# A change to a kernel

A Trainium2 kernel in raw Bass. Each change is traced through the code before it is run; then its result is given, and at the end why.

## The inputs

From the reference program:

~~~python
kernel_name = 'mk_macaron_d1_jaxref_r4_01f609'
_drawn_inputs = setup_inputs
def setup_inputs(seed: int=0):
    np.random.seed(seed)
    _w = jnp.asarray
    def _L0_attn_setup():
        import jax, jax.numpy as jnp
        import numpy as np
        HEAD_NUM = 16
        NEG_BIG = 1000000.0
        key = jax.random.key(seed)
        ks = jax.random.split(key, 5)
        E = 256
        B, S = (1, 1024)
        x = jax.random.normal(ks[0], (B, S, E), dtype=jnp.float32)
        W1 = jax.random.normal(ks[1], (E, 3 * E), dtype=jnp.float32) * (1.0 / np.sqrt(E))
        b1 = jax.random.normal(ks[2], (3 * E,), dtype=jnp.float32) * 0.02
        Wp = jax.random.normal(ks[3], (E, E), dtype=jnp.float32) * (1.0 / np.sqrt(E))
        bp = jax.random.normal(ks[4], (E,), dtype=jnp.float32) * 0.02
        return {'x': x, 'W1': W1, 'b1': b1, 'Wp': Wp, 'bp': bp}
    _L0_attn_in = _L0_attn_setup()
    def _L0_ffn_setup():
        import jax, jax.numpy as jnp
        import numpy as np
        NUM_EXPERTS = 8
        EXPERT_CAPACITY = 2.0
        key = jax.random.key(seed)
        k1, k2, k3, k4 = jax.random.split(key, 4)
        B, T, C, H, E = (4, 1024, 256, 1024, NUM_EXPERTS)
        x = jax.random.normal(k1, (B, T, C), jnp.float32)
        gate_w = jax.random.normal(k2, (C, E), jnp.float32) * 0.02
        w1 = jax.random.normal(k3, (E, C, H), jnp.float32) * 0.02
        w2 = jax.random.normal(k4, (E, H, C), jnp.float32) * 0.02
        return {'x': x, 'gate_w': gate_w, 'w1': w1, 'w2': w2}
    _L0_ffn_in = _L0_ffn_setup()
    _d = {'L0_attn_x': _L0_attn_in['x'], 'L0_attn_W1': _L0_attn_in['W1'], 'L0_attn_b1': _L0_attn_in['b1'], 'L0_attn_Wp': _L0_attn_in['Wp'], 'L0_attn_bp': _L0_attn_in['bp'], 'L0_ffn_gate_w': _L0_ffn_in['gate_w'], 'L0_ffn_w1': _L0_ffn_in['w1'], 'L0_ffn_w2': _L0_ffn_in['w2']}
    _x0 = _d['L0_attn_x']
    _d['L0_attn_x'] = jax.random.normal(jax.random.fold_in(jax.random.key(seed), 1), (4, 1024, 256), dtype=_x0.dtype)
    del _x0
    return _d
def setup_inputs(seed=0):
    import zlib
    import numpy as np
    out = dict(_drawn_inputs(seed))
    spreads = {}
    factors = {'L0_attn_bp': 2.937}
    for name, (base, spread) in spreads.items():
        noise = np.random.default_rng([zlib.crc32(name.encode()), seed]).standard_normal(out[name].shape)
        drawn = base * np.exp(spread * noise) if base else spread * noise
        out[name] = jnp.asarray(drawn.astype(out[name].dtype))
    for name, factor in factors.items():
        out[name] = (out[name] * factor).astype(out[name].dtype)
    return out
~~~

## The kernel

This version passes the check below. Parts that the changes do not touch are left out, as marked.

~~~python
from contextlib import ExitStack
import concourse.bass as bass
from concourse import mybir
ALU = mybir.AluOpType
ACT = mybir.ActivationFunctionType
AX = mybir.AxisListType
F32 = mybir.dt.float32
F32R = mybir.dt.float32r
BF16 = mybir.dt.bfloat16
F16 = mybir.dt.float16
I32 = mybir.dt.int32
U32 = mybir.dt.uint32
P = 128
BANK = 512
LN_EPS = 1e-5
PROB_BITS = 30
ds = bass.ds
class Shapes:
    def __init__(self, x, gate_w, w1):
        self.B, self.T, self.C = x.shape
        self.E = gate_w.shape[1]
        self.H = w1.shape[2]
# ... lines 23 to 34 left out
    def __init__(self, sem, depth):
        self.sem, self.depth = sem, depth
    def start(self, eng):
        eng.sem_inc(self.sem, self.depth)
    def wait_free(self, eng, k):
        eng.wait_ge(self.sem, k + 1)
    def emptied(self, ins):
        ins.then_inc(self.sem, 1)
    def wait_emptied(self, eng, k):
        eng.wait_ge(self.sem, k + 1 + self.depth)
class Chain:
    def __init__(self, eng, sem, base=0):
        self.eng, self.sem, self.base, self.n = eng, sem, base, 0
    def did(self, ins):
        ins.then_inc(self.sem, 1)
        self.n += 1
    def settle(self):
        self.eng.wait_ge(self.sem, self.base + self.n)
# ... lines 53 to 56 left out
class Moments:
    DVE_STEPS = 3
# ... lines 59 to 67 left out
class Gate(Moments):
    DVE_STEPS = Moments.DVE_STEPS + 4
    def __init__(self, s, sb, sem, turn, score, tag, xT=None):
        super().__init__(s, sb, sem, tag)
        self.turn, self.score = turn, score
        self.row = sb(f"row{tag}", [P, s.TT, s.ROW], F32)
        self.xT = xT if xT is not None else sb(f"xT{tag}", [P, s.KC, s.T], F32)[:]
        self.top = sb(f"top{tag}", [P, s.TT], F32)
        self.sub = sb(f"sub{tag}", [P, s.TT, s.E], F32)
        self.ex = sb(f"ex{tag}", [P, s.TT, s.E], F32)
        self.tot = sb(f"tot{tag}", [P, s.TT], F32)
        self.inv = sb(f"inv{tag}", [P, s.TT], F32)
# ... lines 80 to 90 left out
        last = dve.bn_stats(g.stats[:, t, :], x[:, t, :])
# ... lines 92 to 94 left out
        last = dve.bn_aggr(g.mv[:, t, :], g.stats[:, t, :])
# ... lines 96 to 98 left out
def gate_rstd(g, pool, b, power):
    pool.wait_ge(g.var_ready, b + 1)
    pool.tensor_tensor(g.rstd[:], g.ve[:], power[:], ALU.pow).then_inc(g.rstd_ready, 1)
# ... lines 102 to 106 left out
        last = dve.tensor_scalar(g.row[:, t, 0:s.C], x[:, t, :], g.mv[:, t, 0:1], g.rstd[:, t:t + 1],
                                 ALU.subtract, ALU.mult)
# ... lines 109 to 134 left out
def gate_exp(g, act, b):
    act.wait_ge(g.sub_ready, b + 1)
    act.activation(g.ex[:], g.sub[:], ACT.Exp).then_inc(g.ex_ready, 1)
def gate_softmax_front(g, dve, chain, b):
    s = g.s
# ... lines 140 to 144 left out
def gate_softmax_back(g, dve, chain, b, prob):
    s = g.s
    dve.wait_ge(g.ex_ready, b + 1)
    chain.did(dve.tensor_reduce(g.tot[:], g.ex[:], AX.X, ALU.add))
    chain.settle()
    chain.did(dve.reciprocal(g.inv[:], g.tot[:]))
    chain.settle()
    chain.did(dve.tensor_tensor(g.row[:, :, s.C:s.ROW], g.ex[:],
                                g.inv[:].unsqueeze(2).to_broadcast([P, s.TT, s.E]), ALU.mult))
    chain.settle()
# ... lines 155 to 165 left out
def norm_block(nc, s, c, x, table, acc, prob):
    with ExitStack() as ctx:
        sb = lambda n, sh, d: ctx.enter_context(nc.sbuf_tensor(n, sh, d))
        sem = c.sem
        turn = ctx.enter_context(nc.psum_tensor("turn_n", [P, 2, BANK], F32))
        score = ctx.enter_context(nc.psum_tensor("score_n", [P, s.TT, s.E], F32))
# ... lines 172 to 177 left out
        def _(sp):
            gate_start(g, sp)
            sp.dma_start(xin[:], xv[0]).then_inc(x_loaded, 16)
            sp.dma_start(c.gate[:], c.gate_w.rearrange("(k p) e -> p k e", p=P)).then_inc(c.gate_in, 16)
            sp.dma_start(acc, x.rearrange("b t c -> (b t) c")).then_inc(acc_init, 16)
            with sp.Fori(0, s.B - 1) as b:
                sp.wait_ge(g.row_ready, b + 1)
                sp.dma_start(xin[:], xv[b + 1]).then_inc(x_loaded, 16)
                gate_table(g, sp, b, table)
            gate_table(g, sp, s.B - 1, table)
            sp.wait_ge(acc_init, 16)
            sp.wait_ge(g.table_out, 16 * (s.B + 1))
        @block.gpsimd
        def _(pool):
            make_constants(nc, c, s, pool)
            with pool.Fori(0, s.B) as b:
                gate_rstd(g, pool, b, c.power)
        @block.tensor
        def _(pe):
            pe.wait_ge(c.made, c.MADE)
            pe.wait_ge(c.gate_in, 16)
            with pe.Fori(0, s.B) as b:
                gate_turn(g, pe, b, c.ident)
                gate_score(g, pe, b, c.gate)
        @block.scalar
        def _(act):
            with act.Fori(0, s.B) as b:
                gate_copy(g, act, b)
                gate_exp(g, act, b)
        @block.vector
        def _(dve):
            dve.wait_ge(c.made, c.MADE)
            convert_constants(nc, c, dve)
            with dve.Fori(0, s.B) as b:
                chain = Chain(dve, g.dve, b * g.DVE_STEPS)
                dve.wait_ge(x_loaded, 16 * (b + 1))
                gate_stats(g, dve, chain, xin)
                gate_rows(g, dve, b, xin)
                gate_softmax_front(g, dve, chain, b)
                gate_softmax_back(g, dve, chain, b, prob)
                assert chain.n == g.DVE_STEPS
class Constants:
    def __init__(self, nc, ctx, s, gate_w):
        sb = lambda n, sh, d: ctx.enter_context(nc.sbuf_tensor(n, sh, d))
        self.sem = lambda n: ctx.enter_context(nc.semaphore(n))
# ... lines 223 to 244 left out
    MADE = 10
# ... lines 246 to 273 left out
def route_block(nc, s, c, prob, index, tag):
    B, E, TT, BE = s.B, s.E, s.TT, s.BE
    with ExitStack() as ctx:
        sb = lambda n, sh, d: ctx.enter_context(nc.sbuf_tensor(n + tag, sh, d))
        ps = lambda n, sh: ctx.enter_context(nc.psum_tensor(n + tag, sh, F32))
        sem = lambda n: c.sem(n + tag)
# ... lines 280 to 296 left out
        def spread(v):
            return v.rearrange("p (b e) -> p b e", b=B).unsqueeze(2).to_broadcast([P, B, TT, E])
# ... lines 299 to 302 left out
        def running(pe, mask):
            for t in range(TT):
                for before in range(t):
                    pe.matmul(run[:, t, :], c.ones[:], mask[:, :, before, :], start=(before == 0), stop=False)
                last = pe.matmul(run[:, t, :], c.upto[:], mask[:, :, t, :], start=(t == 0), stop=True)
            return last
        block = ctx.enter_context(nc.Block())
# ... lines 310 to 359 left out
        def _(pe):
            hot_ring.start(pe)
            with pe.Fori(0, PROB_BITS) as k:
                pe.wait_ge(tried, k + 1)
                totals(pe, over).then_inc(counted, 1)
            pe.wait_ge(tried, PROB_BITS + 1)
            totals(pe, over)
            running(pe, equal).then_inc(counted, 1)
            pe.wait_ge(tried, PROB_BITS + 2)
            running(pe, fits).then_inc(counted, 1)
            with pe.Fori(0, E) as e:
                for b in range(B):
                    pe.wait_ge(hot_ready, e * B + b + 1)
                    for h in range(s.SH):
                        for t in range(TT):
                            last = pe.matmul(lists[:, ds(e * s.ST + b * s.SH + h, 1)],
                                             hot[:, b % 2, t, h * P:(h + 1) * P], c.tok[:, t:t + 1],
                                             start=(t == 0), stop=(t == TT - 1))
                    hot_ring.emptied(last)
def experts_block(nc, s, c, w1, w2, table, acc, index, tag):
    J, KC, Q, U, C, H = s.J, s.KC, s.Q, s.U, s.C, s.H
    W = Q * P
    WP = KC * H // J
    FIRST, LOOP = 2, 4
    LOOPS = (U - 2 * FIRST) // LOOP
    with ExitStack() as ctx:
        sb = lambda n, sh, d: ctx.enter_context(nc.sbuf_tensor(n + tag, sh, d))
        ps = lambda n, sh: ctx.enter_context(nc.psum_tensor(n + tag, sh, F32))
        sem = lambda n: c.sem(n + tag)
# ... lines 389 to 414 left out
        def dma_total(u, k):
            return 8 * Q * (u - k % 2) + 16 * Q
        def added_total(u, k):
            return dma_total(u, k) + 16 * Q
        def splits(u, k):
            return (J // 2) * (u - k % 2) + J
        def expert(u, k):
            return u // 2 if isinstance(u, int) else (u - k % 2) // 2
# ... lines 423 to 436 left out
        def known(u):
            return isinstance(u, int)
        def at_least(u, least):
            return u >= least if isinstance(u, int) else least <= FIRST
        def before(u, end):
            return u < end if isinstance(u, int) else True
        block = ctx.enter_context(nc.Block())
        @block.sync
        def _(sp):
            w1_v = w1.rearrange("e (k p) h -> e p k h", p=P)
            w2_v = w2.rearrange("e (j p) n -> e p j n", p=P)
            sp.dma_start(w1_in[:], w1_v[0]).then_inc(w1_loaded, 16)
            sp.dma_start(w2_in[:], w2_v[0]).then_inc(w2_loaded, 16)
            with sp.Fori(0, s.E - 1) as e:
                sp.wait_ge(w1_ready, J * (e + 1))
                sp.dma_start(w1_in[:], w1_v[e + 1]).then_inc(w1_loaded, 16)
                sp.wait_ge(w2_ready, J * (e + 1))
                sp.dma_start(w2_in[:], w2_v[e + 1]).then_inc(w2_loaded, 16)
        @block.gpsimd
        def _(pool):
            down_ring.start(pool)
            act_ring.start(pool)
            up_ring.start(pool)
            turn_ring.start(pool)
            def gather(u, k, reused=True):
                if at_least(u, 2):
                    pool.wait_ge(added[k % 2], added_total(u - 4, k))
                pool.tensor_copy(lists[:, k % 4, :], index[:, ds(u * Q, Q)]).then_inc(list_ready, 1)
                if reused:
                    pool.wait_ge(turned, KC * (u - 1))
                    pool.wait_ge(gained, u - 1)
                hold(pool, list_ready, u + 1)
                for q in range(Q):
                    pool.indirect_dma_start(rows[:, k % 2, q, :], None, table,
                                            bass.IndirectOffsetOnAxis(lists[:, k % 4, q:q + 1], 0)
                                            ).then_inc(gathered[k % 2], 16)
            def add(u, k):
                pool.wait_ge(added[k % 2], added_total(u - 2, k))
                for q in range(Q):
                    hold(pool, down_ring.sem, Q * u + q + 1 + down_ring.depth)
                    pool.indirect_dma_start(acc, bass.IndirectOffsetOnAxis(lists[:, k % 4, q:q + 1], 0),
                                            y[:, k % 2, q, :], None, compute_op=ALU.add
                                            ).then_inc(added[k % 2], 16)
            def body(u, k):
                if before(u, U - 2):
                    gather(u + 2, (k + 2) % LOOP)
                if at_least(u, 1):
                    add(u - 1, (k - 1) % LOOP)
            for k in range(2):
                pool.dma_start(y[:, k, 0, :], acc[0:P, :]).then_inc(added[k], 16 * Q)
                gather(k, k, reused=False)
            steps(pool, body)
            add(U - 1, (U - 1) % LOOP)
            for k in range(2):
                pool.wait_ge(added[k], added_total(U - 2 + k, k))
        @block.tensor
        def _(pe):
            def turn_rows(u, k):
                pe.wait_ge(gathered[k % 2], dma_total(u, k))
                for kc in range(KC):
                    turn_ring.wait_free(pe, KC * u + kc)
                    for q in range(Q):
                        last = pe.transpose(turn[:, kc, q * P:(q + 1) * P],
                                            rows[:, k % 2, q, kc * P:(kc + 1) * P], c.ident[:])
                    last.then_inc(turned, 1)
            def multiply_up(u, k):
                b, eb = k % 2, k // 2
                turn_ring.wait_emptied(pe, KC * u + KC - 1)
                pe.wait_ge(w1_ready, splits(u, k))
                for j in range(J):
                    up_ring.wait_free(pe, J * u + j)
                    terms = [(w, x, kc) for kc in range(KC)
                             for w, x in ((w1_hi, xT_hi), (w1_hi, xT_lo), (w1_lo, xT_hi))]
                    for n, (w, x, kc) in enumerate(terms):
                        last = pe.matmul(up[:, j % 4, :], w[:, eb, kc, j * P:(j + 1) * P], x[:, b, kc, :],
                                         start=(n == 0), stop=(n == len(terms) - 1))
                    last.then_inc(up_done, 1)
            def multiply_down(u, k):
                b, eb = k % 2, k // 2
                act_ring.wait_emptied(pe, J * u + J - 1)
                pe.wait_ge(w2_ready, splits(u, k))
                for q in range(Q):
                    down_ring.wait_free(pe, Q * u + q)
                    terms = [(h, w, j) for j in range(J)
                             for h, w in ((h_hi, w2_hi), (h_hi, w2_lo), (h_lo, w2_hi))]
                    for n, (h, w, j) in enumerate(terms):
                        last = pe.matmul(down[:, q % 2, 0:C], h[:, b, j, q * P:(q + 1) * P], w[:, eb, j, :],
                                         start=(n == 0), stop=(n == len(terms) - 1))
                    last.then_inc(down_done, 1)
            def body(u, k):
                if before(u, U - 1):
                    turn_rows(u + 1, (k + 1) % LOOP)
                multiply_up(u, k)
                if at_least(u, 1):
                    multiply_down(u - 1, (k - 1) % LOOP)
            turn_rows(0, 0)
            steps(pe, body)
            multiply_down(U - 1, (U - 1) % LOOP)
        @block.scalar
        def _(act):
            def rows_hi(u, k, reused=True):
                if reused:
                    act.wait_ge(up_done, J * (u - 1))
                for kc in range(KC):
                    act.wait_ge(turned, KC * u + kc + 1)
                    act.activation(xT_hi[:, k % 2, kc, :], turn[:, kc, :], ACT.Copy).then_inc(xs_hi_ready, 1)
            def w1_piece(e, eb, j):
                act.wait_ge(w1_loaded, 16 * (e + 1))
                whole, hi, _ = piece(w1_in, w1_hi, w1_lo, eb, j)
                act.activation(hi, whole, ACT.Copy).then_inc(w1_hi_ready, 1)
            def w2_piece(e, eb, j):
                act.wait_ge(w2_loaded, 16 * (e + 1))
                whole, hi, _ = piece(w2_in, w2_hi, w2_lo, eb, j)
                act.activation(hi, whole, ACT.Copy).then_inc(w2_hi_ready, 1)
            def body(u, k):
                if before(u, U - 1):
                    rows_hi(u + 1, (k + 1) % LOOP, reused=at_least(u, 1))
                for j in range(J):
                    act.wait_ge(up_done, J * u + j + 1)
                    act_ring.wait_free(act, J * u + j)
                    up_ring.emptied(act.activation(act_f[:, j % 2, :], up[:, j % 4, :], ACT.Gelu))
                    if before(u, U - 2):
                        e = expert(u, k) + 1
                        if k % 2 == 0:
                            w1_piece(e, (k // 2 + 1) % 2, j)
                        else:
                            if j == 0 and at_least(u, 2):
                                act.wait_ge(down_done, Q * (u - 1))
                            w2_piece(e, (k // 2 + 1) % 2, j)
            for j in range(J):
                w1_piece(0, 0, j)
            for j in range(J):
                w2_piece(0, 0, j)
            rows_hi(0, 0, reused=False)
            steps(act, body)
        @block.vector
        def _(dve):
            def rows_lo(u, k, reused=True):
                for kc in range(KC):
                    dve.wait_ge(xs_hi_ready, KC * u + kc + 1)
                    turn_ring.emptied(dve.tensor_tensor(xT_lo[:, k % 2, kc, :], turn[:, kc, :],
                                                        xT_hi[:, k % 2, kc, :].bitcast(F32), ALU.subtract))
                dve.wait_ge(gathered[k % 2], dma_total(u, k))
                if reused:
                    down_ring.wait_emptied(dve, Q * (u - 3) - 1)
                dve.tensor_scalar(gain[:, k, :], rows[:, k % 2, :, ds(C + expert(u, k), 1)].rearrange("p q a -> p (q a)"),
                                  0.5, None, ALU.mult).then_inc(gained, 1)
            def w1_piece(e, eb, j):
                dve.wait_ge(w1_hi_ready, J * e + j + 1)
                whole, hi, lo = piece(w1_in, w1_hi, w1_lo, eb, j)
                dve.tensor_tensor(lo, whole, hi.bitcast(F32), ALU.subtract).then_inc(w1_ready, 1)
            def w2_piece(e, eb, j):
                dve.wait_ge(w2_hi_ready, J * e + j + 1)
                whole, hi, lo = piece(w2_in, w2_hi, w2_lo, eb, j)
                dve.tensor_tensor(lo, whole, hi.bitcast(F32), ALU.subtract).then_inc(w2_ready, 1)
            def scale(u, k):
                dve.wait_ge(gained, u + 1)
                dve.wait_ge(added[k % 2], added_total(u - 2, k))
                for q in range(Q):
                    dve.wait_ge(down_done, Q * u + q + 1)
                    down_ring.emptied(dve.tensor_scalar(y[:, k % 2, q, :], down[:, q % 2, 0:C],
                                                        gain[:, k, q:q + 1], None, ALU.mult))
            def body(u, k):
                if before(u, U - 1):
                    rows_lo(u + 1, (k + 1) % LOOP, reused=not (known(u) and u < 3))
                for j in range(J):
                    if j == 0 and not (known(u) and u < 2):
                        dve.wait_ge(down_done, Q * (u - 1))
                    up_ring.wait_emptied(dve, J * u + j)
                    dve.tensor_copy(h_hi[:, k % 2, j, :], act_f[:, j % 2, :]).then_inc(h_hi_ready, 1)
                    if before(u, U - 2):
                        e = expert(u, k) + 1
                        (w1_piece if k % 2 == 0 else w2_piece)(e, (k // 2 + 1) % 2, j)
                    dve.wait_ge(h_hi_ready, J * u + j + 1)
                    act_ring.emptied(dve.tensor_tensor(h_lo[:, k % 2, j, :], act_f[:, j % 2, :],
                                                       h_hi[:, k % 2, j, :].bitcast(F32), ALU.subtract))
                if at_least(u, 1):
                    scale(u - 1, (k - 1) % LOOP)
            for j in range(J):
                w1_piece(0, 0, j)
            for j in range(J):
                w2_piece(0, 0, j)
            rows_lo(0, 0, reused=False)
            steps(dve, body)
            scale(U - 1, (U - 1) % LOOP)
class Slots:
    def __init__(self, ring, filled, order, b):
        assert len(order) % ring.depth == 0, len(order)
        self.ring, self.filled, self.order, self.base = ring, filled, order, b * len(order)
    def fill(self, pe, what):
        k = self.order.index(what)
        self.ring.wait_free(pe, self.base + k)
        return k % self.ring.depth
    def take(self, eng, what):
        k = self.order.index(what)
        eng.wait_ge(self.filled, self.base + k + 1)
        return k % self.ring.depth
    def wait_emptied(self, eng, what):
        self.ring.wait_emptied(eng, self.base + self.order.index(what))
def attention_block(nc, s, c, x1, W1, b1, Wp, bp, x2, table, prob):
    B, T, C, TT, KC = s.B, s.T, s.C, s.TT, s.KC
    NH, G, D = 16, 4, 16
    HG = NH // G
    PART = 3 * D
    ROWS = 4 * D
    STACKING = 2 * 4 * G * 16
    VW = D + 1
    HALF = BANK
    HT = HALF // P
    SCALE = 1.0 / D ** 0.5
    NS = 3
    SETS = [(half, kt) for half in range(2) for kt in range(HT * (half + 1))]
    N = len(SETS)
    MAXES = [(h, qt, k0, min(k0 + BANK, (qt + 1) * P))
             for h in range(G) for qt in range(TT) for k0 in range(0, (qt + 1) * P, BANK)]
    PER_SET = 5
    def maxes(i):
        return MAXES[PER_SET * i:PER_SET * (i + 1)]
    def end_of(half):
        return HT - 1 if half == 0 else N - 1
    def steps():
        for hg in range(HG):
            for i in range(N):
                yield hg, i, ((hg - 1, 1) if i == 2 and hg else (hg, 0) if i == HT + 2 else None)
    TURNS = [(ch, half) for ch in range(KC) for half in range(2)]
    A_ORDER = [("x", n) for n in TURNS]
    for hg in range(HG):
        A_ORDER += [("qk", hg, half) for half in range(2)]
        if hg == 0:
            A_ORDER += [("v", t) for t in range(TT)]
    A_ORDER += [("max", 0) + m for m in MAXES] + [("top", 0)]
    for hg, i, out in steps():
        if hg + 1 < HG:
            A_ORDER += [("max", hg + 1) + m for m in maxes(i)]
            if i == N - 2:
                A_ORDER += [("top", hg + 1)]
        if out:
            A_ORDER += [("out", out)]
    A_ORDER += [("out", (HG - 1, 1))] + [("att", n) for n in TURNS] + [("proj", t) for t in range(TT)] + [("score",)]
    B_ORDER = [(hg, i, h) for hg in range(HG) for i in range(N) for h in range(G)]
    O_ORDER = [("out", (hg, half)) for hg in range(HG) for half in range(2)] + [("row", n) for n in TURNS]
    with ExitStack() as ctx:
        sb = lambda n, sh, d: ctx.enter_context(nc.sbuf_tensor(n + "_a", sh, d))
        ps = lambda n, sh: ctx.enter_context(nc.psum_tensor(n + "_a", sh, F32))
        sem = lambda n: c.sem(n + "_a")
        bankA, bankB, bankO = ps("bankA", [P, 3, BANK]), ps("bankB", [P, 3, BANK]), ps("bankO", [P, 2, BANK])
        gsb = lambda n, sh, d: ctx.enter_context(nc.sbuf_tensor(n, sh, d))
        m1 = Moments(s, gsb, c.sem, "_x1")
        xin = sb("xin", [P, TT, C], F32)
        att = sb("att", [P, TT, C], F32)
        xT_hi, xT_lo = sb("aT_hi", [P, KC, T], F32R), sb("aT_lo", [P, KC, T], F32R)
        wqk_hi, wqk_lo = (sb(n, [P, KC, HG, P], F32R) for n in ("wqk_hi", "wqk_lo"))
        wv_hi, wv_lo = (sb(n, [P, KC, NH, D], F32R) for n in ("wv_hi", "wv_lo"))
        wp_hi, wp_lo = (sb(n, [P, KC, C], F32R) for n in ("wp_hi", "wp_lo"))
        bqk = sb("bqk", [P, HG], F32)
        bv = sb("bv", [P, NH, D], F32)
        bo = sb("bo", [P, C], F32)
        qk_hi, qk_lo = (sb(n, [P, 2, T], F32R) for n in ("qk_hi", "qk_lo"))
        sq, sk = (sb(n, [ROWS + 1, NS, G, T], F32R) for n in ("sq", "sk"))
        val = sb("val", [P, TT, NH * VW + 16], F32)
        ex = sb("expo", [P, 2, G, BANK], F32)
        g = Gate(s, gsb, c.sem, None, None, "_a", xT=ex[:, 0].rearrange("p (k h) q -> p k (h q)", k=KC))
        oT = sb("oT", [P, T], F32)
        tops = sb("tops", [P, G, TT, 2], F32)
        ntop = sb("ntop", [P, G * TT], F32)
        ntopT = sb("ntopT", [G * TT, P], F32R)
        inv = sb("invs", [P, 2, HT, G], F32)
        A_filled, B_filled, O_filled = sem("A_filled"), sem("B_filled"), sem("O_filled")
        ringA, ringB, ringO = Ring(sem("A_free"), 3), Ring(sem("B_free"), 3), Ring(sem("O_free"), 2)
        w_loaded, w_hi_ready, w_ready, b_loaded, ones_in, filled = (
            sem(n) for n in ("w_loaded", "w_hi_ready", "w_ready", "b_loaded", "ones_in", "filled"))
        x_loaded, an_ready, hi_ready = (sem(n) for n in ("x_loaded", "an_ready", "hi_ready"))
        stacked, top_in = [sem(f"stacked{k}") for k in range(NS)], [sem(f"top_in{k}") for k in range(NS)]
        ntop_ready, masked, ex_used = (sem(n) for n in ("ntop_ready", "masked", "ex_used"))
        att_dve, att_ready, pool_steps, biased, x2_ready, x2_out = (
            sem(n) for n in ("att_dve", "att_ready", "pool_steps", "biased", "x2_ready", "x2_out"))
        HI_PER = 2 * len(TURNS) + 2 * HG
        DIAG = 2 * HT
        def slots(b):
            return (Slots(ringA, A_filled, A_ORDER, b), Slots(ringB, B_filled, B_ORDER, b),
                    Slots(ringO, O_filled, O_ORDER, b))
        def turns(hg, b):
            return b * len(range(hg % NS, HG, NS)) + hg // NS + 1
        def cols(i):
            half, kt = SETS[i]
            return max(kt - HT * half, 0) * P
        def crosses(i):
            half, kt = SETS[i]
            return kt + 1 if kt >= HT * half else 0
        flat = g.row[:].rearrange("p t r -> p (t r)")
        W1_in = flat[:, 0:KC * PART * NH].rearrange("p (k h r) -> p k h r", k=KC, r=PART)
        Wp_in = flat[:, KC * PART * NH:KC * (PART * NH + C)].rearrange("p (k n) -> p k n", k=KC)
        SPLITS = [(W1_in[:, k, :, 0:2 * D], *(w[:, k].rearrange("p a (g r) -> p (a g) r", g=G) for w in (wqk_hi, wqk_lo)))
                  for k in range(KC)]
        SPLITS += [(W1_in[:, k, :, 2 * D:PART], wv_hi[:, k], wv_lo[:, k]) for k in range(KC)]
        SPLITS += [(Wp_in[:, k], wp_hi[:, k], wp_lo[:, k]) for k in range(KC)]
        block = ctx.enter_context(nc.Block())
        @block.sync
        def _(sp):
            for r in (ringA, ringB, ringO):
                r.start(sp)
            sp.sem_inc(g.table_out, 16)
            sp.sem_inc(x2_out, 16)
            x1_v = x1.rearrange("(b t p) c -> b p t c", b=B, p=P)
            x2_v = x2.rearrange("(b t p) c -> b p t c", b=B, p=P)
            sp.dma_start(xin[:], x1_v[0]).then_inc(x_loaded, 16)
            sp.dma_start(W1_in.rearrange("p k h r -> p k (h r)"), W1.rearrange("(k p) n -> p k n", p=P)).then_inc(w_loaded, 16)
            sp.dma_start(Wp_in, Wp.rearrange("(k p) n -> p k n", p=P)).then_inc(w_loaded, 16)
            with nc.allow_non_contiguous_dma(reason="biases, a few hundred bytes each"):
                for h in range(NH):
                    sp.dma_start(bqk[32 * (h % G):32 * (h % G) + 2 * D, h // G:h // G + 1],
                                 b1[PART * h:PART * h + 2 * D].unsqueeze(1)).then_inc(b_loaded, 16)
                sp.dma_start(bv[:], b1.rearrange("(h r) -> h r", h=NH)[:, 2 * D:PART].unsqueeze(0).to_broadcast([P, NH, D])
                             ).then_inc(b_loaded, 16)
                sp.dma_start(bo[:], bp.unsqueeze(0).to_broadcast([P, C])).then_inc(b_loaded, 16)
            sp.wait_ge(filled, 1)
            for k in range(NS):
                sp.dma_start(sk[ROWS:ROWS + 1, k, :, :].bitcast(F32), ex[0:1].rearrange("p a (m g) q -> p (a m) (g q)", g=2)).then_inc(ones_in, 16)
            def stack(hg, b, A):
                k, q = hg % NS, hg % 2
                A.wait_emptied(sp, ("qk", hg, 1))
                if hg >= NS:
                    sp.wait_ge(ex_used, N * (HG * b + hg - NS + 1))
                for h in range(G):
                    lo, mid, up = 32 * h, 32 * h + D, 32 * h + 2 * D
                    for n, part in enumerate((qk_hi, qk_lo, qk_hi, qk_lo)):
                        sp.dma_start(sq[n * D:(n + 1) * D, k, h, :].bitcast(F32), part[lo:mid, q, :].bitcast(F32)).then_inc(stacked[k], 16)
                    for n, part in enumerate((qk_hi, qk_hi, qk_lo, qk_lo)):
                        sp.dma_start(sk[n * D:(n + 1) * D, k, h, :].bitcast(F32), part[mid:up, q, :].bitcast(F32)).then_inc(stacked[k], 16)
            def top_rows(hg, A):
                k = hg % NS
                A.wait_emptied(sp, ("top", hg))
                sp.dma_start(sq[ROWS:ROWS + 1, k, :, :].bitcast(F32).rearrange("p g (t q) -> p (g t) q", q=P),
                             ntopT[:].bitcast(F32)).then_inc(top_in[k], 16)
            with sp.Fori(0, B) as b:
                A, _, _ = slots(b)
                for hg in range(NS):
                    stack(hg, b, A)
                for hg in range(HG):
                    top_rows(hg, A)
                    if hg >= 1 and hg + NS - 1 < HG:
                        stack(hg + NS - 1, b, A)
                sp.wait_ge(x2_ready, TT * (b + 1))
                sp.dma_start(x2_v[b], att[:]).then_inc(x2_out, 16)
                sp.dma_start(xin[:], x1_v[(b + 1) % B]).then_inc(x_loaded, 16)
                gate_table(g, sp, b, table)
            sp.wait_ge(x2_out, 16 * (B + 1))
            sp.wait_ge(g.table_out, 16 * (B + 1))
            sp.wait_ge(x_loaded, 16 * (B + 1))
        @block.gpsimd
        def _(pool):
            pool.memset(ex[0:1], 1.0).then_inc(filled, 1)
            pool.memset(tops[:], -3e38).then_inc(filled, 1)
            pool.memset(val[:], 1.0).then_inc(filled, 1)
            pool.wait_ge(b_loaded, 16 * (NH + 2))
            with pool.Fori(0, B) as b:
                _, Bs, _ = slots(b)
                gate_rstd(m1, pool, b, c.power)
                pool.wait_ge(an_ready, b + 1)
                pool.tensor_tensor(xin[:], xin[:], bo[:].unsqueeze(1).to_broadcast([P, TT, C]), ALU.add).then_inc(biased, 1)
                for hg in range(HG):
                    for i in range(N):
                        if crosses(i):
                            Bs.wait_emptied(pool, (hg, i, G - 1))
                            pool.sem_inc(pool_steps, 1)
                            pool.affine_select(out=ex[:, i % 2, :, 0:P], in_=ex[:, i % 2, :, 0:P], compare_op=ALU.is_ge,
                                               fill=0.0, base=0, pattern=[[0, G], [1, P]],
                                               channel_multiplier=-1).then_inc(masked, 1)
                gate_rstd(g, pool, b, c.power)
        @block.tensor
        def _(pe):
            def split3(out, lhs, rhs, n, last):
                pe.matmul(out, lhs[0], rhs[0], start=(n == 0), stop=False)
                pe.matmul(out, lhs[0], rhs[1], start=False, stop=False)
                return pe.matmul(out, lhs[1], rhs[0], start=False, stop=last)
            def turn(slots, bank, src, name):
                for n in TURNS:
                    ch, half = n
                    k = slots.fill(pe, (name, n))
                    for t in range(HT):
                        last = pe.transpose(bank[:, k, t * P:(t + 1) * P],
                                            src[:, HT * half + t, ch * P:(ch + 1) * P], c.ident[:])
                    last.then_inc(slots.filled, 1)
            def project_qk(A, hg):
                for half in range(2):
                    k = A.fill(pe, ("qk", hg, half))
                    for ch in range(KC):
                        cut = slice(half * HALF, (half + 1) * HALF)
                        last = split3(bankA[:, k, :], (wqk_hi[:, ch, hg, :], wqk_lo[:, ch, hg, :]),
                                      (xT_hi[:, ch, cut], xT_lo[:, ch, cut]), ch, ch == KC - 1)
                    last.then_inc(A_filled, 1)
            def project_rows(A, name, w_hi, w_lo):
                for t in range(TT):
                    k = A.fill(pe, (name, t))
                    for ch in range(KC):
                        cut = slice(t * P, (t + 1) * P)
                        last = split3(bankA[:, k, 0:C], (xT_hi[:, ch, cut], xT_lo[:, ch, cut]),
                                      (w_hi[:, ch], w_lo[:, ch]), ch, ch == KC - 1)
                    last.then_inc(A_filled, 1)
            def scores_for_max(A, hg, m):
                h, qt, k0, k1 = m
                a = A.fill(pe, ("max", hg) + m)
                crossing = k1 == (qt + 1) * P
                last = pe.matmul(bankA[:, a, 0:k1 - k0], sq[0:ROWS, hg % NS, h, qt * P:(qt + 1) * P],
                                 sk[0:ROWS, hg % NS, h, k0:k1], start=True, stop=not crossing)
                if crossing:
                    last = pe.matmul(bankA[:, a, k1 - k0 - P:k1 - k0], c.identb[:], c.later[:], start=False, stop=True)
                last.then_inc(A_filled, 1)
            def turn_tops(A, b, hg):
                pe.wait_ge(ntop_ready, HG * b + hg + 1)
                a = A.fill(pe, ("top", hg))
                pe.transpose(bankA[0:G * TT, a, 0:P], ntop[:], c.ident[:]).then_inc(A_filled, 1)
            def scores(Bs, hg, i, h):
                half, kt = SETS[i]
                q0 = half * HALF + cols(i)
                k = Bs.fill(pe, (hg, i, h))
                pe.matmul(bankB[:, k, 0:HALF - cols(i)], sk[:, hg % NS, h, kt * P:(kt + 1) * P],
                          sq[:, hg % NS, h, q0:(half + 1) * HALF], start=True, stop=True).then_inc(B_filled, 1)
            def weigh(Bs, Os, b, hg, i):
                half, kt = SETS[i]
                Bs.wait_emptied(pe, (hg, i, G - 1))
                if crosses(i):
                    pe.wait_ge(masked, DIAG * (HG * b + hg) + crosses(i))
                out = ("out", (hg, half))
                k = Os.fill(pe, out) if kt == 0 else O_ORDER.index(out) % 2
                for h in range(G):
                    v0 = VW * (hg * G + h)
                    last = pe.matmul(bankO[32 * h:32 * (h + 1), k, cols(i):HALF], val[:, kt, v0:v0 + 32],
                                     ex[:, i % 2, h, 0:HALF - cols(i)], start=(kt == 0), stop=(i == end_of(half)))
                last.then_inc(ex_used, 1)
                if i == end_of(half):
                    pe.wait_ge(ex_used, N * (HG * b + hg) + i + 1)
                    pe.sem_inc(O_filled, 1)
            def turn_sums(A, Os, out):
                Os.wait_emptied(pe, ("out", out))
                a = A.fill(pe, ("out", out))
                for t in range(HT):
                    q0 = out[1] * HALF + t * P
                    last = pe.transpose(bankA[:, a, t * P:(t + 1) * P], oT[:, q0:q0 + P], c.ident[:])
                last.then_inc(A_filled, 1)
            pe.wait_ge(w_ready, len(SPLITS))
            pe.wait_ge(ones_in, 16 * NS)
            with pe.Fori(0, B) as b:
                A, Bs, Os = slots(b)
                pe.wait_ge(an_ready, b + 1)
                turn(A, bankA, att, "x")
                A.wait_emptied(pe, ("x", TURNS[-1]))
                for hg in range(HG):
                    project_qk(A, hg)
                    if hg == 0:
                        project_rows(A, "v", wv_hi, wv_lo)
                pe.wait_ge(stacked[0], STACKING * turns(0, b))
                for m in MAXES:
                    scores_for_max(A, 0, m)
                turn_tops(A, b, 0)
                before = None
                for hg, i, out in steps():
                    more = maxes(i) if hg + 1 < HG else []
                    if i == 0:
                        pe.wait_ge(top_in[hg % NS], 16 * turns(hg, b))
                        if more:
                            pe.wait_ge(stacked[(hg + 1) % NS], STACKING * turns(hg + 1, b))
                    for h in range(G):
                        scores(Bs, hg, i, h)
                        for m in more[h:h + 1] if h < G - 1 else more[h:]:
                            scores_for_max(A, hg + 1, m)
                    if before:
                        weigh(Bs, Os, b, *before)
                    before = (hg, i)
                    if hg + 1 < HG and i == N - 2:
                        turn_tops(A, b, hg + 1)
                    if out:
                        turn_sums(A, Os, out)
                weigh(Bs, Os, b, *before)
                turn_sums(A, Os, (HG - 1, 1))
                pe.wait_ge(att_ready, b + 1)
                turn(A, bankA, att, "att")
                A.wait_emptied(pe, ("att", TURNS[-1]))
                project_rows(A, "proj", wp_hi, wp_lo)
                pe.wait_ge(g.row_ready, b + 1)
                turn(Os, bankO, g.row, "row")
                Os.wait_emptied(pe, ("row", TURNS[-1]))
                a = A.fill(pe, ("score",))
                for t in range(TT):
                    for ch in range(KC):
                        last = pe.matmul(bankA[:, a, t * s.E:(t + 1) * s.E], g.xT[:, ch, t * P:(t + 1) * P],
                                         c.gate[:, ch, :], start=(ch == 0), stop=(ch == KC - 1))
                last.then_inc(A_filled, 1)
        @block.scalar
        def _(act):
            def high(A, what, out, func=ACT.Copy, **bias):
                k = A.take(act, what)
                act.activation(out, bankA[:, k, :], func, **bias).then_inc(hi_ready, 1)
            act.wait_ge(w_loaded, 32)
            for whole, hi, _ in SPLITS:
                act.activation(hi, whole, ACT.Copy).then_inc(w_hi_ready, 1)
            act.wait_ge(b_loaded, 16 * (NH + 2))
            act.wait_ge(ones_in, 16 * NS)
            with act.Fori(0, B) as b:
                A, Bs, Os = slots(b)
                def copy_sums(out):
                    k = Os.take(act, ("out", out))
                    hg, half = out
                    if hg:
                        A.wait_emptied(act, ("out", (hg - 1, half)))
                    Os.ring.emptied(act.activation(oT[:, half * HALF:(half + 1) * HALF], bankO[:, k, :], ACT.Copy))
                for n in TURNS:
                    high(A, ("x", n), xT_hi[:, n[0], n[1] * HALF:(n[1] + 1) * HALF])
                for hg in range(HG):
                    if hg >= 2:
                        act.wait_ge(stacked[(hg - 2) % NS], STACKING * turns(hg - 2, b))
                    for half in range(2):
                        high(A, ("qk", hg, half), qk_hi[:, hg % 2, half * HALF:(half + 1) * HALF], ACT.Identity,
                             bias=bqk[:, hg:hg + 1])
                for hg, i, _ in steps():
                    n = hg * N + i
                    for h in range(G):
                        k = Bs.take(act, (hg, i, h))
                        if h == 0:
                            if n >= 2:
                                act.wait_ge(ex_used, N * HG * b + n - 1)
                        Bs.ring.emptied(act.activation(ex[:, i % 2, h, 0:HALF - cols(i)], bankB[:, k, 0:HALF - cols(i)],
                                                       ACT.Exp, scale=SCALE))
                    if i == HT:
                        copy_sums((hg, 0))
                    if i == 0 and hg:
                        copy_sums((hg - 1, 1))
                copy_sums((HG - 1, 1))
                for n in TURNS:
                    high(A, ("att", n), xT_hi[:, n[0], n[1] * HALF:(n[1] + 1) * HALF])
                for n in TURNS:
                    k = Os.take(act, ("row", n))
                    Os.ring.emptied(act.activation(g.xT[:, n[0], n[1] * HALF:(n[1] + 1) * HALF], bankO[:, k, :], ACT.Copy))
                A.wait_emptied(act, ("score",))
                act.activation(g.ex[:], g.sub[:], ACT.Exp).then_inc(g.ex_ready, 1)
        @block.vector
        def _(dve):
            for n, (whole, hi, lo) in enumerate(SPLITS):
                dve.wait_ge(w_hi_ready, n + 1)
                dve.tensor_tensor(lo, whole, hi.bitcast(F32), ALU.subtract).then_inc(w_ready, 1)
            dve.wait_ge(filled, 3)
            dve.wait_ge(w_ready, len(SPLITS))
            with dve.Fori(0, B) as b:
                A, _, _ = slots(b)
                norm = Chain(dve, m1.dve, Moments.DVE_STEPS * b)
                gate = Chain(dve, g.dve, Gate.DVE_STEPS * b)
                HEAD_STEPS = 2 * HG
                heads = Chain(dve, att_dve, HEAD_STEPS * b)
                def rest(nth, what, out, hi, bias=None):
                    k = A.take(dve, what)
                    dve.wait_ge(hi_ready, HI_PER * b + nth + 1)
                    ringA.emptied(dve.tensor_tensor(out, bankA[:, k, :], hi.bitcast(F32), ALU.subtract) if bias is None else
                                  dve.scalar_tensor_tensor(out, bankA[:, k, :], bias, hi.bitcast(F32), ALU.add, ALU.subtract))
                def rest_turned(first, name):
                    for n, (ch, half) in enumerate(TURNS):
                        cut = slice(half * HALF, (half + 1) * HALF)
                        rest(first + n, (name, (ch, half)), xT_lo[:, ch, cut], xT_hi[:, ch, cut])
                def largest(hg, m):
                    h, qt, k0, k1 = m
                    k = A.take(dve, ("max", hg) + m)
                    ringA.emptied(dve.tensor_reduce(tops[:, h, qt, k0 // BANK:k0 // BANK + 1], bankA[:, k, 0:k1 - k0],
                                                    AX.X, ALU.max))
                def negate_tops(hg):
                    A.wait_emptied(dve, ("max", hg) + MAXES[-1])
                    dve.tensor_reduce(ntop[:].rearrange("p (g t) -> p g t", g=G), tops[:], AX.X, ALU.max,
                                      negate=True).then_inc(ntop_ready, 1)
                def copy_tops(hg):
                    k = A.take(dve, ("top", hg))
                    if hg >= 1:
                        dve.wait_ge(top_in[(hg - 1) % NS], 16 * turns(hg - 1, b))
                    ins = dve.tensor_copy(ntopT[:], bankA[0:G * TT, k, 0:P])
                    ringA.emptied(ins)
                def divide(out):
                    hg, half = out
                    k = A.take(dve, ("out", out))
                    sums = bankA[:, k, :].rearrange("p (t g d) -> p t g d", t=HT, g=G)
                    heads.did(dve.reciprocal(inv[:, half].unsqueeze(3), sums[:, :, :, D:D + 1]))
                    heads.settle()
                    to = att[:, HT * half:HT * (half + 1), hg * G * D:(hg + 1) * G * D]
                    ringA.emptied(dve.tensor_tensor(to.rearrange("p t (g d) -> p t g d", g=G), sums[:, :, :, 0:D],
                                                    inv[:, half].unsqueeze(3).to_broadcast([P, HT, G, D]), ALU.mult))
                dve.wait_ge(x_loaded, 16 * (b + 1))
                gate_stats(m1, dve, norm, xin)
                dve.wait_ge(m1.rstd_ready, b + 1)
                dve.wait_ge(x2_out, 16 * (b + 1))
                for t in range(TT):
                    last = dve.tensor_scalar(att[:, t, :], xin[:, t, :], m1.mv[:, t, 0:1], m1.rstd[:, t:t + 1],
                                             ALU.subtract, ALU.mult)
                last.then_inc(an_ready, 1)
                rest_turned(0, "x")
                nth = len(TURNS)
                for hg in range(HG):
                    for half in range(2):
                        cut = slice(half * HALF, (half + 1) * HALF)
                        rest(nth, ("qk", hg, half), qk_lo[:, hg % 2, cut], qk_hi[:, hg % 2, cut], bqk[:, hg:hg + 1])
                        nth += 1
                    if hg == 0:
                        for t in range(TT):
                            k = A.take(dve, ("v", t))
                            ringA.emptied(dve.tensor_tensor(
                                val[:, t, 0:NH * VW].rearrange("p (h w) -> p h w", w=VW)[:, :, 0:D],
                                bankA[:, k, 0:C].rearrange("p (h d) -> p h d", d=D), bv[:], ALU.add))
                for m in MAXES:
                    largest(0, m)
                negate_tops(0)
                copy_tops(0)
# ... lines 1043 to 1057 left out
                for t in range(TT):
                    k = A.take(dve, ("proj", t))
                    ins = dve.tensor_tensor(att[:, t, :], bankA[:, k, 0:C], xin[:, t, :], ALU.add)
                    ringA.emptied(ins)
                A.wait_emptied(dve, ("proj", TT - 1))
# ... lines 1063 to 1065 left out
                k = A.take(dve, ("score",))
                score = bankA[:, k, 0:TT * s.E].rearrange("p (t e) -> p t e", e=s.E)
                gate.did(dve.tensor_reduce(g.top[:], score, AX.X, ALU.max))
                gate.settle()
# ... lines 1070 to 1073 left out
def macaron_layer(nc, x, W1, b1, Wp, bp, gate_w, w1, w2, out):
    s = Shapes(x, gate_w, w1)
    with ExitStack() as ctx:
        c = Constants(nc, ctx, s, gate_w)
        prob = ctx.enter_context(nc.sbuf_tensor("prob", [P, s.BE * s.TT], F32))
        index = ctx.enter_context(nc.sbuf_tensor("index", [P, s.E * s.ST], U32))
        table = nc.dram_tensor("table", (s.B * s.T, s.ROW), F32).ap()
        x1 = nc.dram_tensor("x1", (s.B * s.T, s.C), F32).ap()
# ... lines 1082 to 1088 left out
_INS = ["L0_attn_x", "L0_attn_W1", "L0_attn_b1", "L0_attn_Wp", "L0_attn_bp", "L0_ffn_gate_w", "L0_ffn_w1", "L0_ffn_w2"]
_OUTS = [((4, 1024, 256), "float32")]
def kernel(**inputs):
# ... lines 1092 to 1097 left out
    for name in _INS:
        a = _np.ascontiguousarray(inputs[name])
        arrays[f"in_{name}_dram"] = a
        args.append(nc.dram_tensor(f"in_{name}_dram", a.shape, _mybir.dt.from_np(a.dtype), kind="ExternalInput").ap())
    for i, (shape, dtype) in enumerate(_OUTS):
        dt = _mybir.dt.from_np(_np.dtype(dtype))
        args.append(nc.dram_tensor(f"out_{i}_dram", shape, dt, kind="ExternalOutput").ap())
# ... lines 1105 to 1109 left out
~~~

## The check

Each version is built for the chip and then run in the instruction-level simulator with its race detector on. The run must end, and the outputs must be finite and agree with the reference within bounds. A version can fail by a data race, a semaphore race, a deadlock, NaN or inf, wrong values, a read of memory that it has not written, or a refusal by the build. The simulator fills memory that was never written with NaN and refuses most reads of bytes that still belong to an earlier tile.

## Change 1, to the kernel above

~~~diff
--- before.py
+++ after.py
@@ -639,7 +639,7 @@
     HG = NH // G
     PART = 3 * D
     ROWS = 4 * D
-    STACKING = 2 * 4 * G * 16
+    STACKING = 16 * (2 * 4 * G + 1)
     VW = D + 1
     HALF = BANK
     HT = HALF // P
@@ -692,7 +692,7 @@
         bv = sb("bv", [P, NH, D], F32)
         bo = sb("bo", [P, C], F32)
         qk_hi, qk_lo = (sb(n, [P, 2, T], F32R) for n in ("qk_hi", "qk_lo"))
-        sq, sk = (sb(n, [ROWS + 1, NS, G, T], F32R) for n in ("sq", "sk"))
+        sq, sk = (sb(n, [P, NS, G, T], F32R) for n in ("sq", "sk"))
         val = sb("val", [P, TT, NH * VW + 16], F32)
         ex = sb("expo", [P, 2, G, BANK], F32)
         g = Gate(s, gsb, c.sem, None, None, "_a", xT=ex[:, 0].rearrange("p (k h) q -> p k (h q)", k=KC))
@@ -703,8 +703,8 @@
         inv = sb("invs", [P, 2, HT, G], F32)
         A_filled, B_filled, O_filled = sem("A_filled"), sem("B_filled"), sem("O_filled")
         ringA, ringB, ringO = Ring(sem("A_free"), 3), Ring(sem("B_free"), 3), Ring(sem("O_free"), 2)
-        w_loaded, w_hi_ready, w_ready, b_loaded, ones_in, filled = (
-            sem(n) for n in ("w_loaded", "w_hi_ready", "w_ready", "b_loaded", "ones_in", "filled"))
+        w_loaded, w_hi_ready, w_ready, b_loaded, filled, padded = (
+            sem(n) for n in ("w_loaded", "w_hi_ready", "w_ready", "b_loaded", "filled", "padded"))
         x_loaded, an_ready, hi_ready = (sem(n) for n in ("x_loaded", "an_ready", "hi_ready"))
         stacked, top_in = [sem(f"stacked{k}") for k in range(NS)], [sem(f"top_in{k}") for k in range(NS)]
         ntop_ready, masked, ex_used = (sem(n) for n in ("ntop_ready", "masked", "ex_used"))
@@ -749,14 +749,14 @@
                 sp.dma_start(bv[:], b1.rearrange("(h r) -> h r", h=NH)[:, 2 * D:PART].unsqueeze(0).to_broadcast([P, NH, D])
                              ).then_inc(b_loaded, 16)
                 sp.dma_start(bo[:], bp.unsqueeze(0).to_broadcast([P, C])).then_inc(b_loaded, 16)
-            sp.wait_ge(filled, 1)
-            for k in range(NS):
-                sp.dma_start(sk[ROWS:ROWS + 1, k, :, :].bitcast(F32), ex[0:1].rearrange("p a (m g) q -> p (a m) (g q)", g=2)).then_inc(ones_in, 16)
+            sp.wait_ge(filled, 2)
+            sp.wait_ge(padded, 1)
             def stack(hg, b, A):
                 k, q = hg % NS, hg % 2
                 A.wait_emptied(sp, ("qk", hg, 1))
                 if hg >= NS:
                     sp.wait_ge(ex_used, N * (HG * b + hg - NS + 1))
+                sp.dma_start(sq[ROWS:ROWS + 1, k, :, :].bitcast(F32), sk[ROWS + 1:ROWS + 2, k, :, :].bitcast(F32)).then_inc(stacked[k], 16)
                 for h in range(G):
                     lo, mid, up = 32 * h, 32 * h + D, 32 * h + 2 * D
                     for n, part in enumerate((qk_hi, qk_lo, qk_hi, qk_lo)):
@@ -785,9 +785,10 @@
             sp.wait_ge(x_loaded, 16 * (B + 1))
         @block.gpsimd
         def _(pool):
-            pool.memset(ex[0:1], 1.0).then_inc(filled, 1)
-            pool.memset(tops[:], -3e38).then_inc(filled, 1)
-            pool.memset(val[:], 1.0).then_inc(filled, 1)
+            pool.memset(sk[ROWS:P, :, :, :].bitcast(F32), 0.0).then_inc(filled, 1)
+            pool.wait_ge(filled, 1)
+            pool.memset(sk[ROWS:ROWS + 1, :, :, :].bitcast(F32), 1.0).then_inc(filled, 1)
+            pool.wait_ge(filled, 2)
             pool.wait_ge(b_loaded, 16 * (NH + 2))
             with pool.Fori(0, B) as b:
                 _, Bs, _ = slots(b)
@@ -837,8 +838,8 @@
                 h, qt, k0, k1 = m
                 a = A.fill(pe, ("max", hg) + m)
                 crossing = k1 == (qt + 1) * P
-                last = pe.matmul(bankA[:, a, 0:k1 - k0], sq[0:ROWS, hg % NS, h, qt * P:(qt + 1) * P],
-                                 sk[0:ROWS, hg % NS, h, k0:k1], start=True, stop=not crossing)
+                last = pe.matmul(bankA[:, a, 0:k1 - k0], sq[:, hg % NS, h, qt * P:(qt + 1) * P],
+                                 sk[:, hg % NS, h, k0:k1], start=True, stop=not crossing)
                 if crossing:
                     last = pe.matmul(bankA[:, a, k1 - k0 - P:k1 - k0], c.identb[:], c.later[:], start=False, stop=True)
                 last.then_inc(A_filled, 1)
@@ -875,7 +876,8 @@
                     last = pe.transpose(bankA[:, a, t * P:(t + 1) * P], oT[:, q0:q0 + P], c.ident[:])
                 last.then_inc(A_filled, 1)
             pe.wait_ge(w_ready, len(SPLITS))
-            pe.wait_ge(ones_in, 16 * NS)
+            pe.wait_ge(filled, 2)
+            pe.wait_ge(padded, 3)
             with pe.Fori(0, B) as b:
                 A, Bs, Os = slots(b)
                 pe.wait_ge(an_ready, b + 1)
@@ -931,7 +933,6 @@
             for whole, hi, _ in SPLITS:
                 act.activation(hi, whole, ACT.Copy).then_inc(w_hi_ready, 1)
             act.wait_ge(b_loaded, 16 * (NH + 2))
-            act.wait_ge(ones_in, 16 * NS)
             with act.Fori(0, B) as b:
                 A, Bs, Os = slots(b)
                 def copy_sums(out):
@@ -974,7 +975,10 @@
             for n, (whole, hi, lo) in enumerate(SPLITS):
                 dve.wait_ge(w_hi_ready, n + 1)
                 dve.tensor_tensor(lo, whole, hi.bitcast(F32), ALU.subtract).then_inc(w_ready, 1)
-            dve.wait_ge(filled, 3)
+            dve.memset(sq[ROWS:P, :, :, :].bitcast(F32), 0.0).then_inc(padded, 1)
+            dve.memset(tops[:], -3e38).then_inc(padded, 1)
+            dve.memset(val[:], 1.0).then_inc(padded, 1)
+            dve.wait_ge(padded, 3)
             dve.wait_ge(w_ready, len(SPLITS))
             with dve.Fori(0, B) as b:
                 A, _, _ = slots(b)
~~~

### Trace

1. Hunks in order.
 - `STACKING` goes from 2·4·4·16 = 512 to 16·(32+1) = 528.
 - `sq`, `sk` go from 65 to 128 partitions, with the free shape [3, 4, 1024] kept.
 - Semaphore `ones_in` goes and `padded` comes.
 - SP waits `filled` ≥ 2 and `padded` ≥ 1 in place of issuing the ones DMAs. `stack` gains one DMA, `sk` row 65 to `sq` row 64 of slot k.
 - Pool now memsets `sk[64:128]` to 0 and then `sk[64:65]` to 1. Its memsets of `ex[0:1]`, `tops` and `val` go.
 - `scores_for_max` contracts over all 128 rows.
 - PE waits `filled` 2 and `padded` 3. ACT loses its `ones_in` wait.
 - DVE memsets `sq[64:128]`, `tops` and `val`, each incrementing `padded`, then waits for 3.

2. Space. A tile with fewer partitions still reserves its bytes on all 128, so `sq` and `sk` stay at 3·4·1024·4 = 49152 bytes per partition each. No other buffer changes size, and the semaphore count is unchanged (one out, one in).

3. Does 528 match the increments? `stack` issues 1 zero DMA plus, for each of 4 heads, 4 + 4 copies: 33 DMAs, 33·16 = 528. Slot 0 is used by hg 0 and 3, so `turns(0, b)` = 2b+1 and `turns(3, b)` = 2b+2. Slots 1 and 2 are used once per batch. For b = 0, PE waits 528 on `stacked[0]` for hg 0 and 1056 for hg 3. For b = 3 they are 7·528 and 8·528. Can a later turn's increments meet an earlier turn's wait? `stack(3)` waits `ex_used` ≥ 12·(4b+1), which comes after PE has passed its turn-0 wait and run hg 0, so the full count meant all 33 DMAs had landed. ACT's waits for hg 2 and 3 use the same constant, on `stacked[0]` and `stacked[1]`; they scale with it.

4. Who writes each newly read byte before its first read?
 - `sk` rows 64 to 127 are zeroed by Pool, `filled` = 1. Pool waits for that before `sk[64:65]` is set to 1.0, so the write-after-write on partition 64 is ordered by a semaphore. Then `filled` = 2.
 - `sq` rows 64 to 127 are zeroed by DVE, the first `padded` increment.
 - Rows 0 to 63 come from the stacking DMAs.
 - PE waits `filled` ≥ 2 and `padded` ≥ 3, so both paddings are complete before any matmul. No row of the 128 stays unwritten.

5. The zero DMA: `sq[ROWS:ROWS+1, k]` from `sk[ROWS+1:ROWS+2, k]`. Source row 65 is 0 from the first Pool memset, and SP waited `filled` ≥ 2. Nobody writes row 65 afterwards: the stack copies end at row 63 and the ones cover row 64. The destination was memset by DVE, with SP waiting `padded` ≥ 1. Could an increment other than that of the `sq` memset supply this 1? All three `padded` increments are on DVE, whose queue is strict FIFO in the Trainium skill's PSUM and TensorE pages, and the `sq` memset comes first, so the first increment belongs to it. Shapes are [1, 4, 1024] on both sides, float32 views, with no cast for an HWDGE queue.

6. Values in `scores_for_max`. Row 64 contributes `sq[64]`·1, so `sq[64]` must be 0 while the maxima of that hg are computed. Batch 0, hg 0: zeroed, and PE waits 528. `top_rows(0)` overwrites row 64 only after `A.wait_emptied(sp, ("top", 0))`. That follows DVE's `copy_tops`, then PE's `turn_tops`, then `ntop_ready`, then `negate_tops`, which waits for the last max slot to be emptied. All max matmuls of hg 0 have therefore finished.
 Interleaved case: the hg+1 maxima are spread over sets i. N = 12, `MAXES` holds 4·(4+8) = 48 and `PER_SET` is 5, so i = 0..9 cover 48, and `turn_tops` comes at i = 10. The write for hg+1 again comes after its maxima. `top_rows(hg)` writes slot hg % 3 while the maxima read (hg+1) % 3, a different slot.

7. Does the zero DMA collide with readers or with the earlier top write? Slot 0, hg 3: SP waits `ex_used` ≥ 12·(4b+1). PE issues all of hg 0's `scores` before the last `weigh` of hg 0, and matmuls complete in program order, so readers of row 64 are done. PE waited `top_in[0]` before those scores, so the top DMA had landed too. That chain orders DMA against DMA without leaning on queue order.
 Next batch, hg 0: `A.wait_emptied(sp, ("qk", 0, 1))` for b+1 comes from DVE after PE's projection of batch b+1, which is after every score of batch b, slot 0's hg 3 included. Slots 1 and 2 follow the same way. In the other direction, `top_rows(3)` in slot 0 must land after the zero of `stack(3)`: PE waits `stacked[0]` at hg 2, i = 0 before hg 3's maxima, and the top turn depends on them. This closes for all four groups.

8. `scores` after the change: `sk[:, ...]` and `sq[:, ...]` now span 128 rows. Rows 65 to 127 are 0·0, row 64 is 1·(−top), rows 0 to 63 are unchanged. The result is the same sum. Contraction 128, output at most 512 fp32 columns: legal. Both operands start at partition 0.

9. Moved memsets. `tops` is first written by `largest` and `val` by the "v" additions, both on DVE after `dve.wait_ge(padded, 3)`. PE reads `val` after its own `padded` ≥ 3 and after slot A is emptied of "v". The stationary slice `v0:v0+32` reaches 17·15+32 = 287 of 288 columns, all covered by the 1.0 memset.

10. Removed `ex[0:1]` memset and ACT's wait. They protected only the ones DMAs, which read `ex` row 0. Does anything else read `ex` before it is written? `weigh` reads `0:HALF-cols(i)`, exactly what ACT writes, and Pool's `affine_select` reads `0:P`, inside that range (HALF − cols is at least 128). `g.xT` aliases `ex` and is written by ACT before the score matmuls. Nothing depended on the memset.

11. Deadlock at the start? SP issues x, W1, Wp and bias loads before waiting `padded`. DVE reaches its memset after the splits, which need `w_hi_ready` from ACT, which needs `w_loaded` 32, already issued. Pool's memsets wait for nothing outside. No cycle forms.

12. Operand legality. Memsets start at partition 64 over 64 or 1 partitions of SBUF, through float32 views at 4-byte addresses. Pool touches no PSUM. Whether the builder wants a rounding producer for float32r bytes written by a memset, the Trainium skill does not say. 0.0 and 1.0 need no rounding, and the stacking DMAs already write the same tensors through float32 views. Lines 1043 to 1057 are left out; whether they name `ones_in` is not visible.

13. Weighing. The riskiest new access is the zeroing of `sq` row 64 in each `stack`, between the old top row and the new maxima. It is closed before by the `ex_used` or `wait_emptied` wait and after by `STACKING` = 528. No fault was found in counts, order or values. The residue is a builder rule on float32r memsets. The forecast is a pass.

Verdict before the run: it passes the check (chance of passing: 88 in 100).

### Result

The version passed the check.

## Why change 1 passed

A near version failed with a data race:

~~~text
RaceCondition: Serialization hazard (Pool instruction with Q7 core 0 writing SBUF partitions 64-79 then Pool instruction with Q7 core 4 writing SBUF partitions 64-79): the earlier instruction is Pool instruction #173 and engine Pool is only synchronized with Pool instructions through #172 when the current instruction issues; two Q7 cores both reading, or both writing, the same 16 SBUF partitions at the same time can corrupt data and hang the Pool engine (seen on trn2 hardware). Make the Pool engine wait for the earlier instruction's completion before it issues the current one.
Earlier instruction:
[cut]
~~~

From that version to this one:

~~~diff
--- before.py
+++ after.py
@@ -789,4 +789,5 @@
             pool.wait_ge(filled, 1)
             pool.memset(sk[ROWS:ROWS + 1, :, :, :].bitcast(F32), 1.0).then_inc(filled, 1)
+            pool.wait_ge(filled, 2)
             pool.wait_ge(b_loaded, 16 * (NH + 2))
             with pool.Fori(0, B) as b:
~~~

The place that could most easily break is Pool's own start. `pool.memset(sk[ROWS:ROWS + 1, ...], 1.0)` starts at partition 64, so Q7 core 0 serves partitions 64-79. The next Pool compute, `pool.tensor_tensor(g.rstd[:], ...)` in `gate_rstd`, spans all partitions from 0, so core 4 writes 64-79. The bytes differ, yet two cores write the same 16 partitions.

The rule comes from the message: Pool must wait for the earlier instruction's completion. The GPSIMD page adds that consecutive Pool instructions are no barrier between cores. `pool.wait_ge(filled, 2)` supplies that wait.

The near version lacks only this line. Its message names core 0, then core 4, on partitions 64-79, with Pool synchronized through #172 but not #173. The pair is likely the ones memset and `gate_rstd`. Nothing else orders them: `b_loaded` comes from SP's DMAs, and `var_ready` comes from DVE, which now waits `padded` and no longer `filled`.

The earlier kernel's Pool memsets (`ex[0:1]`, `tops[:]`, `val[:]`) all start at partition 0, so each core keeps its own partitions, and `dve.wait_ge(filled, 3)` also stood before the batch loop. Between the two new memsets both starts are 64, and `pool.wait_ge(filled, 1)` orders them.

On a chip. No chip run of this version is shown, and a pass in the simulator leaves that open.

The trace in hindsight. The forecast was right. The counts recompute: 33 DMAs give 528, N is 12, `MAXES` has 48 entries, and `val` is read to column 287 of 288. Steps 3 to 7 close the stacking and the row 64 reuse.

The gap is on Pool. Step 4 treats only `pool.wait_ge(filled, 1)` and the overlapping bytes. No step tests the second memset against `gate_rstd`, nor mentions Pool's own wait for 2, so the line the near version lacked went unexamined. The pass settles step 12's builder doubt about the float32r memsets, and the one about `ones_in` in left-out lines.

To carry over. When a Pool compute instruction is added whose operand starts at a partition other than 0, map its Q7 cores from that start and check that Pool waits for its completion before a neighbouring Pool instruction with another start writes the same 16 partitions, even in a different tensor.
